# A change to a kernel

A Trainium2 kernel in Tile. Each change is traced through the code before it is run; then its result is given, and at the end why.

## The inputs

From the reference program:

~~~python
kernel_name = 'mk_recurrent_d2_jaxref_r8_d990b6'
~~~

The reference program's inputs, by name, type and shape:

~~~text
L0_attn_x: float32 [8, 1024, 128]
L0_attn_time_mix_k: float32 [1, 1, 128]
L0_attn_time_mix_v: float32 [1, 1, 128]
L0_attn_time_mix_r: float32 [1, 1, 128]
L0_attn_time_decay: float32 [16, 8]
L0_attn_time_first: float32 [16, 8]
L0_attn_Wk: float32 [128, 128]
L0_attn_Wv: float32 [128, 128]
L0_attn_Wr: float32 [128, 128]
L0_attn_Wo: float32 [128, 128]
L0_attn_ln_g: float32 [128]
L0_attn_ln_b: float32 [128]
L0_ffn_w_gate: float32 [352, 128]
L0_ffn_w_up: float32 [352, 128]
L0_ffn_w_down: float32 [128, 352]
L1_attn_Wq: float32 [1024, 128]
L1_attn_Wk: float32 [1024, 128]
L1_attn_Wv: float32 [1024, 128]
L1_attn_wq_conv: float32 [1024, 1, 4]
L1_attn_wk_conv: float32 [1024, 1, 4]
L1_attn_wv_conv: float32 [1024, 1, 4]
L1_attn_Wfa: float32 [128, 128]
L1_attn_Wfb: float32 [1024, 128]
L1_attn_Wb: float32 [8, 128]
L1_attn_Wga: float32 [128, 128]
L1_attn_Wgb: float32 [1024, 128]
L1_attn_A_log: float32 [8]
L1_attn_dt_bias: float32 [8, 128]
L1_attn_o_norm_w: float32 [128]
L1_attn_Wo: float32 [128, 1024]
L1_ffn_W1: float32 [4, 128, 512]
L1_ffn_b1: float32 [4, 512]
L1_ffn_W2: float32 [4, 512, 128]
L1_ffn_b2: float32 [4, 128]
L1_ffn_Wg: float32 [128, 4]
L1_ffn_bg: float32 [4]
~~~

## The kernel

This version passes the check below. Parts that the changes do not touch are left out, as marked.

~~~python
from contextlib import ExitStack
import concourse.bass as bass
import concourse.tile as tile
from concourse import mybir
from concourse._compat import with_exitstack
F32 = mybir.dt.float32
I32 = mybir.dt.int32
AF = mybir.ActivationFunctionType
ALU = mybir.AluOpType
AX = mybir.AxisListType
PSUM = bass.MemoryType.PSUM
DRAM = bass.MemoryType.DRAM
P = 128
NBP = 4
NC4 = 4
H = 8
LN_EPS = 1e-5
FI = 352
FCH = ((0, 128), (128, 128), (256, 96))
class K:
    def __init__(self, tc):
        self.tc = tc
        self.nc = tc.nc
    def t(self, pool, shape, tag, dt=F32):
        return pool.tile(shape, dt, name=tag, tag=tag)
def make_ident(nc, ident):
    nc.gpsimd.memset(ident, 0.0)
    nc.gpsimd.affine_select(out=ident, in_=ident, pattern=[[-1, P]], compare_op=ALU.not_equal,
                            fill=1.0, base=0, channel_multiplier=1)
def rsqrt(k, pool, v, n, tag):
    nc = k.nc
    y = k.t(pool, [P, n], tag + "_y")
    t = k.t(pool, [P, n], tag + "_nt")
    nc.vector.tensor_scalar(out=y.bitcast(I32), in0=v.bitcast(I32), scalar1=1, scalar2=None, op0=ALU.logical_shift_right)
    nc.vector.tensor_scalar(out=y.bitcast(I32), in0=y.bitcast(I32), scalar1=-1, scalar2=0x5F3759DF, op0=ALU.mult, op1=ALU.add)
    for _ in range(3):
        nc.gpsimd.tensor_tensor(out=t, in0=y, in1=y, op=ALU.mult)
        nc.gpsimd.tensor_tensor(out=t, in0=t, in1=v, op=ALU.mult)
        nc.gpsimd.tensor_scalar(out=t, in0=t, scalar1=-0.5, scalar2=1.5, op0=ALU.mult, op1=ALU.add)
        nc.gpsimd.tensor_tensor(out=y, in0=y, in1=t, op=ALU.mult)
    return y
# ... lines 42 to 60 left out
def load_weights(k, I, cst, c0, tmp, ps):
# ... lines 62 to 64 left out
    ld = nc.sync.dma_start
    def w(name, shape, src=None, eng=None, pool=None):
        a = k.t(pool or cst, shape, name)
        (eng or nc.sync).dma_start(out=a, in_=src if src is not None else I[name])
        return a
# ... lines 70 to 78 left out
    dexp = k.t(c0, [P, 1], "dexp")
    nc.scalar.activation(out=dexp, in_=td, func=AF.Exp)
    nc.vector.tensor_copy(k.decay, dexp.to_broadcast([P, 256]))
    k.tf = w("tf", [P, 1], pool=c0)
    lngb = w("lngb", [P, 2], pool=c0)
    wo = w("wo0T", [P, P], pool=c0)
# ... lines 85 to 90 left out
    k.bo0 = k.t(c0, [P, P], "bo0")
    nc.scalar.copy(k.bo0, pb[:, :P])
    nc.vector.tensor_scalar(out=wo, in0=wo, scalar1=lngb[:, 0:1], scalar2=None, op0=ALU.mult)
    pm = k.t(ps, [P, 512], "g")
    nc.tensor.matmul(pm[:, :P], lhsT=ones, rhs=wo, start=True, stop=True)
    k.wo0 = k.t(c0, [P, P], "wo0")
    nc.vector.tensor_tensor(out=k.wo0, in0=wo, in1=pm[:, :P], op=ALU.subtract)
    k.wgq = k.t(c0, [P, 2, FI], "wgq")
    for i, nm in enumerate(("wgate", "wup")):
        for o, n in FCH:
            r = k.t(tmp, [P, P], "wraw")[:n]
# ... lines 102 to 104 left out
            nc.tensor.transpose(pt[:, :n], r, k.ident[:n, :n])
            nc.scalar.copy(k.wgq[:, i, o:o + n], pt[:, :n])
    r = k.t(tmp, [P, FI], "wdraw")
    nc.sync.dma_start(out=r, in_=I["wdown"])
    quant(k, tmp, r, r, FI // 16, "wq22")
    k.wdq = k.t(c0, [P, 3, P], "wdq")
    for i, (o, n) in enumerate(FCH):
        pt = k.t(ps, [P, 512], "g")
        nc.tensor.transpose(pt[:n, :P], r[:, o:o + n], k.ident)
        nc.scalar.copy(k.wdq[:n, i, :], pt[:n, :P])
    k.cw = w("conv", [P, 2, H, 4])
    k.wfa = w("wfaT", [P, P])
    k.wfb = w("wfbT", [P, 1024])
    k.wb = w("wbT", [P, H])
    k.wga = w("wgaT", [P, P])
    al = w("alog", [P, H], I["alog"].to_broadcast([P, H]))
    k.negA = k.t(cst, [P, H], "negA")
    nc.scalar.activation(out=k.negA, in_=al, func=AF.Exp)
    nc.vector.tensor_scalar(out=k.negA, in0=k.negA, scalar1=-1.0, scalar2=None, op0=ALU.mult)
    k.dt = w("dt", [P, H])
    k.onw = w("onw", [P, 1])
# ... lines 126 to 129 left out
def value_weights(k, I, D, pool):
    nc = k.nc
    for i in range(4):
        wv = k.t(pool, [P, 256], "wv0")
        nc.sync.dma_start(out=wv, in_=I["wqkvT"][:, 2, 256 * i:256 * i + 256])
        cv = k.t(pool, [P, 4, 256], "cv0")
        nc.sync.dma_start(out=cv, in_=I["convv"][:, :, 256 * i:256 * i + 256].to_broadcast([P, 4, 256]))
        nc.vector.tensor_tensor(out=cv, in0=cv, in1=wv.unsqueeze(1).to_broadcast([P, 4, 256]), op=ALU.mult)
        nc.sync.dma_start(out=D["wv"][i], in_=cv)
def layer0(k, I, D, ctx):
    tc, nc = k.tc, k.nc
    wk = ctx.enter_context(tc.tile_pool(name="p1", bufs=2))
    st1 = ctx.enter_context(tc.tile_pool(name="p1s", bufs=2))
    ps = ctx.enter_context(tc.tile_pool(name="ps1", bufs=8, space=PSUM))
# ... lines 144 to 147 left out
    G = lambda: k.t(ps, [P, 512], "g")
    for bp in range(NBP):
        prev = None
        for c in range(NC4):
            g = bp * 4 + c
# ... lines 153 to 158 left out
            if c == 0:
                nc.vector.memset(xnT[:, :, 0:1], 0.0)
            else:
                nc.vector.tensor_copy(xnT[:, :, 0:1], prev["xnT"][:, :, 256:257])
            pt = G()
            for j in range(4):
                nc.tensor.transpose(pt[:, P * j:P * j + P], xn[:, j, :], k.ident)
            nc.scalar.copy(xnT[:, :, 1:257], pt.rearrange("p (b t) -> p b t", b=2))
            pr = []
            for i in range(3):
                q = G()
                q3 = q.rearrange("p (b t) -> p b t", b=2)
                nc.tensor.matmul(q3, lhsT=k.w0a[:, i, :], rhs=xnT[:, :, 1:257], start=True, stop=False)
                nc.tensor.matmul(q3, lhsT=k.w0b[:, i, :], rhs=xnT[:, :, 0:256], start=False, stop=True)
                pr.append(q)
            kk = k.t(wk, [P, 512], "k0")
            nc.scalar.copy(kk, pr[0])
            kv = k.t(wk, [P, 512], "kv0")
            nc.vector.tensor_tensor(out=kv, in0=pr[1], in1=kk, op=ALU.mult)
            sc = k.t(wk, [P, 2, 256], "scan")
            for b in range(2):
                nc.vector.tensor_tensor_scan(
                    out=sc[:, b, :], data0=k.decay, data1=kv[:, 256 * b:256 * b + 256],
                    initial=0.0 if c == 0 else prev["scan"][:, b, 255:256], op0=ALU.mult, op1=ALU.add)
            o = k.t(wk, [P, 512], "o0")
            nc.vector.scalar_tensor_tensor(out=kv, in0=kv, scalar=k.tf[:, 0:1], in1=sc.rearrange("p b t -> p (b t)"),
                                           op0=ALU.mult, op1=ALU.add)
            nc.vector.tensor_tensor(out=o, in0=kv, in1=pr[2], op=ALU.mult)
            prev = {"xnT": xnT, "scan": sc}
            po = G()
# ... lines 189 to 191 left out
            vo = k.t(st1, [P, 4], "vo")
            nc.vector.tensor_scalar(out=vo, in0=mv[:, :, 1], scalar1=LN_EPS, scalar2=None, op0=ALU.add)
            rs = rsqrt(k, st1, vo, 4, "rso")
            pw = G()
# ... lines 196 to 205 left out
            xqT = k.t(wk, [P, 512], "xqT")
            nc.scalar.copy(xqT, px)
            h = k.t(wk, [P, 4, FI], "h0")
            for j in range(4):
                pg, pu = G(), G()
                nc.tensor.matmul(pg[:, :FI], lhsT=xqT[:, P * j:P * j + P], rhs=k.wgq[:, 0, :], start=True, stop=True)
                nc.tensor.matmul(pu[:, :FI], lhsT=xqT[:, P * j:P * j + P], rhs=k.wgq[:, 1, :], start=True, stop=True)
                nc.scalar.activation(out=h[:, j, :], in_=pg[:, :FI], func=AF.Silu)
                nc.vector.tensor_tensor(out=h[:, j, :], in0=h[:, j, :], in1=pu[:, :FI], op=ALU.mult)
            hv = h.rearrange("p j f -> p (j f)")
            quant(k, wk, hv, hv, 4 * FI // 16, "qh")
            hT = k.t(wk, [P, 4, 3, P], "hT")
            for j in range(4):
                ph = G()
                for i, (f, n) in enumerate(FCH):
                    nc.tensor.transpose(ph[:n, P * i:P * i + P], h[:, j, f:f + n], k.ident)
                nc.scalar.copy(hT[:, j, 0:2, :], ph[:, 0:256].rearrange("p (i t) -> p i t", i=2))
                nc.scalar.copy(hT[:96, j, 2, :], ph[:96, 256:384])
            pd = G()
            for j in range(4):
                for i, (f, n) in enumerate(FCH):
                    nc.tensor.matmul(pd[:, P * j:P * j + P], lhsT=hT[:n, j, i, :], rhs=k.wdq[:n, i, :],
                                     start=(i == 0), stop=(i == 2))
            gg = k.t(wk, [P, 512], "g0")
            nc.scalar.activation(out=gg, in_=pd, func=AF.Silu)
            sv = s.rearrange("p j c -> p (j c)")
            nc.vector.tensor_mul(gg, gg, sv)
            x2 = k.t(wk, [P, 4, P], "x2")
            nc.vector.tensor_tensor(out=x2.rearrange("p j c -> p (j c)"), in0=gg,
                                    in1=xg.rearrange("p j c -> p (j c)"), op=ALU.add)
            nc.sync.dma_start(out=D["x2"][g], in_=x2)
            xn2 = layernorm(k, st1, wk, x2, "ln2")
            pt = G()
            for j in range(4):
                nc.tensor.transpose(pt[:, P * j:P * j + P], xn2[:, j, :], k.ident)
            xp = k.t(wk, [P, 2, 256], "xp1")
            nc.scalar.copy(xp.rearrange("p b t -> p (b t)"), pt)
            nc.sync.dma_start(out=D["xTp"][:, 2 * bp:2 * bp + 2, 3 + 256 * c:3 + 256 * c + 256], in_=xp)
def stats(k, pool, srcs, tag):
    nc = k.nc
    n = len(srcs)
    st = k.t(pool, [P, n, 6], tag + "_st")
    mv = k.t(pool, [P, n, 2], tag + "_mv")
    for j, s in enumerate(srcs):
        nc.vector.bn_stats(out=st[:, j, :], in_=s)
        nc.vector.bn_aggr(out=mv[:, j, :], in_=st[:, j, :])
    return mv
def layernorm(k, pool, wk, x, tag):
    nc = k.nc
    mv = stats(k, pool, [x[:, j, :] for j in range(4)], tag)
    v = k.t(pool, [P, 4], tag + "_v")
    nc.vector.tensor_scalar(out=v, in0=mv[:, :, 1], scalar1=LN_EPS, scalar2=None, op0=ALU.add)
    rs = rsqrt(k, pool, v, 4, tag)
    xn = k.t(wk, [P, 4, P], tag + "_xn")
    for j in range(4):
        nc.vector.tensor_scalar(out=xn[:, j, :], in0=x[:, j, :], scalar1=mv[:, j, 0:1], scalar2=rs[:, j:j + 1],
                                op0=ALU.subtract, op1=ALU.mult)
    return xn
def view(a, off, dims):
    return bass.AP(tensor=a.tensor, offset=a.offset + off, ap=[a.ap[0], *dims])
class Attn:
    def __init__(self, k, I, D, out, ctx):
        self.k, self.I, self.D, self.out = k, I, D, out
        tc, nc = k.tc, k.nc
        E = ctx.enter_context
        pool = lambda name, bufs, **kw: E(tc.tile_pool(name=name, bufs=bufs, **kw))
        self.sb = pool("sb", 1)
        self.pj = pool("pj", 1, space=PSUM)
        self.lv = pool("lv", 2, space=PSUM)
        self.gp = pool("gp", 4, space=PSUM)
        self.dr = pool("dr2", 2, space=DRAM)
        self.S = [self.t([P, H, P], "S%d" % b) for b in range(2)]
        self.vf = [self.t([P, 8, P], "vf%d" % i) for i in range(2)]
        self.af = [self.t([P, 8, P], "af%d" % i) for i in range(2)]
        self.vt = self.t([P, 8, 64], "vt")
        self.vb = self.t([P, 1024], "vb")
        self.U = self.t([P, 1024], "U")
        for a in self.vf + self.af + [self.vt, self.vb, self.U]:
            nc.gpsimd.memset(a, 0.0)
        nc.gpsimd.memset(self.vb[:, 0:1024:33], 1.0)
        self.nv = 0
        self.last = None
    def t(self, shape, tag, bufs=1):
        return self.sb.tile(shape, F32, name=tag, tag=tag, bufs=bufs)
    def G(self):
        return self.k.t(self.gp, [P, 512], "g")
    def tab(self, inst):
        if self.last is not None:
            self.k.tc.add_manual_dep(inst.ins, self.last.name,
                                     mybir.DependencyInfo(mybir.DependencyClass.NoSync, mybir.DependencyReason.DATA),
                                     reason="table order")
        self.last = inst.ins
    def run(self, batches):
        nx = self.prep(batches[0])
        for i in range(4):
            self.keys(nx, i)
            self.decays(nx, i)
            self.levels(nx, i)
        self.solve(nx)
        for n, g in enumerate(batches):
            cur, nx = nx, None
            if n + 1 < len(batches):
                nx = self.prep(batches[n + 1])
            for i in range(4):
                self.merge(cur, i)
                self.values(cur, i)
                if nx:
                    self.keys(nx, i)
                self.state(cur, i)
                if nx:
                    self.decays(nx, i)
                    self.levels(nx, i)
                self.output(cur, i)
            if nx:
                self.solve(nx)
            self.experts(cur)
    def prep(self, g):
        k, nc = self.k, self.k.nc
        bp, c = g // 4, g % 4
        B = {"g": g}
        xp = B["xp"] = self.t([P, 2, 260], "xp", 2)
        nc.sync.dma_start(out=xp, in_=self.D["xTp"][:, 2 * bp:2 * bp + 2, 256 * c:256 * c + 260])
        fa = B["fa"] = self.t([P, 512], "fa")
        pf = self.G()
        nc.tensor.matmul(pf.rearrange("p (b t) -> p b t", b=2), lhsT=k.wfa, rhs=xp[:, :, 4:260], start=True, stop=True)
        nc.scalar.copy(fa, pf)
        pb = self.G()
        for j in range(4):
            nc.tensor.matmul(pb[:, 8 * j:8 * j + 8], lhsT=self.tok(xp, j), rhs=k.wb, start=True, stop=True)
        be = B["beta"] = self.t([P, 4, H], "beta", 2)
        bv = be.rearrange("p j h -> p (j h)")
        self.tab(nc.scalar.activation(out=bv, in_=pb[:, :32], func=AF.Sigmoid))
        B["ssk"] = self.t([P, H, 4], "ssk", 2)
        B["ssq"] = self.t([P, H, 4], "ssq", 2)
        dt = lambda shape, tag: self.k.t(self.dr, shape, tag)
        B["dM"] = dt([4, 8, 4, 32, 162], "dM")
        B["dB"] = dt([4, P, 8, 96], "dB")
        B["dK"] = dt([4, P, 8, P], "dK")
        B["pairs"] = [{} for _ in range(4)]
        return B
    @staticmethod
    def tok(xp, j, shift=0):
        o = 3 - shift + P * (j % 2)
        return xp[:, j // 2, o:o + P]
    def keys(self, B, i):
        k, nc = self.k, self.k.nc
        V = nc.vector
        r = B["pairs"][i]
        F = r["F"] = self.t([P, 2, 2, 512], "F", 5)
        M = r["M"] = self.t([P, 8, 162], "M")
        w2 = self.t([P, 2, 256], "wqk", 2)
        nc.sync.dma_start(out=w2, in_=self.I["wqkvT"][:, 0:2, 256 * i:256 * i + 256])
        for hl in range(2):
            h = 2 * i + hl
            for n in range(2):
                q = 1 - n
                pp = k.t(self.pj, [P, 2, 512], "pj")
                for b in range(2):
                    nc.tensor.matmul(pp[:, b, :259], lhsT=w2[:, q, P * hl:P * hl + P], rhs=B["xp"][:, b, 0:259], start=True, stop=True)
                yt = self.t([P, 512], "y", 3)
                y = yt.rearrange("p (b t) -> p b t", b=2)
                w = k.cw[:, q, h, :]
                nc.scalar.activation(out=y, in_=pp[:, :, 3:259], func=AF.Copy, scale=w[:, 3:4])
                for j in range(3):
                    V.scalar_tensor_tensor(out=y, in0=pp[:, :, j:j + 256], scalar=w[:, j:j + 1], in1=y, op0=ALU.mult, op1=ALU.add)
                self.tab(nc.scalar.activation(out=F[:, n, hl, :], in_=yt, func=AF.Silu))
        for hl in range(2):
            h = 2 * i + hl
            pk, pq = self.G(), self.G()
            for j in range(4):
                cs = slice(P * j, P * j + P)
                nc.tensor.transpose(pk[:, cs], F[:, 0, hl, cs], k.ident)
                nc.tensor.transpose(pq[:, cs], F[:, 1, hl, cs], k.ident)
            kn = self.t([P, 512], "kn")
            nc.scalar.copy(kn, pk)
            jk = self.t([P, P], "junk")
            jd = self.t([P, P], "junkd")
            for j in range(4):
                cs = slice(P * j, P * j + P)
                nc.scalar.activation(out=jk, in_=pk[:, cs], func=AF.Square, accum_out=B["ssk"][:, h, j:j + 1])
                nc.scalar.activation(out=jk, in_=pq[:, cs], func=AF.Square, accum_out=B["ssq"][:, h, j:j + 1])
                V.scalar_tensor_tensor(out=jd, in0=pq[:, cs], scalar=1.0, in1=kn[:, cs], op0=ALU.mult,
                                       op1=ALU.mult, accum_out=M[:, 4 * hl + j, 161:162])
        v = self.t([P, 8], "kv_v", 2)
        V.tensor_scalar(out=v, in0=B["ssk"][:, 2 * i:2 * i + 2, :].rearrange("p h j -> p (h j)"), scalar1=128e-6,
                        scalar2=None, op0=ALU.add)
        rv = self.t([P, 8], "kv_r", 2)
        V.reciprocal(rv, v)
        V.tensor_tensor(out=M[:, :, 80].rearrange("p (h j) -> p h j", h=2), in0=rv.rearrange("p (h j) -> p h j", h=2),
                        in1=B["beta"][:, :, 2 * i:2 * i + 2].rearrange("p j h -> p h j"), op=ALU.mult)
        y = rsqrt(k, self.sb, v, 8, "kv")
        ik = r["ik"] = self.t([P, 8], "ik", 5)
        nc.gpsimd.tensor_tensor(out=ik, in0=y, in1=v, op=ALU.mult)
    def decays(self, B, i):
        k, nc = self.k, self.k.nc
        V = nc.vector
        r = B["pairs"][i]
        a = r["a"] = self.t([P, 1024], "a", 2)
        RR = self.t([P, 1024], "R")
        EE = r["KB"] = self.t([P, 1024], "KB", 2)
        first = True
        for hl in range(2):
            h = 2 * i + hl
            cs = slice(512 * hl, 512 * hl + 512)
            pz = self.G()
            nc.tensor.matmul(pz, lhsT=k.wfb[:, P * h:P * h + P], rhs=B["fa"], start=True, stop=True)
            dt = k.dt[:, h:h + 1]
            nc.scalar.activation(out=EE[:, cs], in_=pz, func=AF.Abs, bias=dt)
            nc.scalar.activation(out=RR[:, cs], in_=pz, func=AF.Relu, bias=dt)
        self.tab(nc.scalar.activation(out=EE, in_=EE, func=AF.Exp, scale=-1.0))
        self.tab(nc.scalar.activation(out=a, in_=EE, func=AF.Ln, bias=1.0))
        V.tensor_add(RR, RR, a)
        V.tensor_scalar(out=a, in0=EE, scalar1=1.0, scalar2=-1.0, op0=ALU.add, op1=ALU.add)
        V.tensor_sub(EE, EE, a)
        V.tensor_add(RR, RR, EE)
        for hl in range(2):
            h = 2 * i + hl
            cs = slice(512 * hl, 512 * hl + 512)
            self.tab(nc.scalar.activation(out=a[:, cs], in_=RR[:, cs], func=AF.Exp, scale=k.negA[:, h:h + 1]))
    def levels(self, B, i):
        k, nc = self.k, self.k.nc
        V = nc.vector
        r = B["pairs"][i]
        F, M, tot = r["F"], r["M"], r["a"]
        KB = r["KB"]
        A = self.t([P, 8, 96], "A")
        V.tensor_tensor(out=KB, in0=F[:, 0].rearrange("p h t -> p (h t)"), in1=tot, op=ALU.mult)
        Fm = F.rearrange("p i h t -> p i (h t)")
        for l in range(7):
            hh = 1 << l
            if l % 2 == 0:
                la = k.t(self.lv, [P, 512], "lv")
            for u in range(8):
                o = la[:, 256 * (l % 2) + 32 * u:256 * (l % 2) + 32 * u + 32]
# ... lines 440 to 445 left out
                else:
                    if l == 6:
                        o = la[:, 64 * u:64 * u + 64]
                    for b in range(0, P, 2 * hh):
                        L = slice(P * u + b, P * u + b + hh)
                        R = slice(P * u + b + hh, P * u + b + 2 * hh)
# ... lines 452 to 460 left out
            V.tensor_tensor(out=Kl, in0=Kl, in1=tr.unsqueeze(2).to_broadcast([P, nb, hh]), op=ALU.mult)
            nt = self.t([P, nb], "tot%d" % l, 5 if l == 6 else 1)
            V.tensor_tensor(out=nt, in0=tl, in1=tr, op=ALU.mult)
            tot = nt
            if l % 2 == 1:
                lv = la.rearrange("p (l u i e) -> p i l u e", l=2, u=8, i=2)
                for q in range(2):
                    o = 81 * q + 16 * (l - 1)
                    if l < 5:
                        nc.scalar.copy(M[:, :, o:o + 32].rearrange("p u (l e) -> p l u e", l=2), lv[:, q])
                    else:
                        nc.scalar.copy(M[:, :, o:o + 16], lv[:, q, 0])
            if l == 5:
                nc.scalar.copy(A[:, :, 0:32], la[:, 256:512].rearrange("p (u e) -> p u e", u=8))
            if l == 6:
                nc.scalar.copy(A[:, :, 32:96], la.rearrange("p (u e) -> p u e", u=8))
        r["gam"] = tot
        for qd in range(4):
            nc.sync.dma_start(out=B["dM"][i, :, qd].rearrange("u s e -> s u e"), in_=M[32 * qd:32 * qd + 32])
        nc.sync.dma_start(out=B["dB"][i], in_=A)
        kb = self.t([P, 8, P], "kbw")
        for hl in range(2):
            pk = self.G()
            for j in range(4):
                nc.tensor.transpose(pk[:, P * j:P * j + P], KB[:, 512 * hl + P * j:512 * hl + P * j + P], k.ident)
            nc.scalar.copy(kb[:, 4 * hl:4 * hl + 4, :], pk.rearrange("p (u d) -> p u d", u=4))
        nc.sync.dma_start(out=B["dK"][i], in_=kb)
    def solve(self, B):
        k, nc = self.k, self.k.nc
        V = nc.vector
        dM = B["dM"].rearrange("i u q s e -> (i u q) s e")
        U, vb = self.U, self.vb
        w = self.t([P, 32], "w")
        wn = self.t([P, 32], "wn")
        U3, vb3 = U.rearrange("p (a b) -> p a b", a=32), vb.rearrange("p (a b) -> p a b", a=32)
        for q in (1, 0):
            for half in range(2):
                pk = self.t([P, 16 * 81], "pk")
                nc.sync.dma_start(out=pk.rearrange("p (s e) -> p s e", s=16), in_=dM[:, 16 * half:16 * half + 16, 81 * q:81 * q + 81])
                o = 16 * half
                if q == 0:
                    nc.scalar.copy(w[:, o:o + 16], pk[:, 80:16 * 81:81])
                    nc.scalar.mul(wn[:, o:o + 16], w[:, o:o + 16], -1.0)
                else:
                    nc.scalar.copy(U[:, 33 * o:33 * o + 16 * 33 - 32:33], pk[:, 80:16 * 81:81])
                for l in range(5):
                    hh = 1 << l
                    nb = max(8 // hh, 1)
                    if l == 4 and half == 1:
                        continue
                    src = view(pk, 16 * l + (8 if half and l < 4 else 0), [[2 * hh * 81 + hh, nb], [81, hh], [1, hh]])
                    dst = view(U, 33 * o + hh, [[2 * hh * 32 + 2 * hh, nb], [32, hh], [1, hh]])
                    if q == 0:
                        V.tensor_tensor(out=dst, in0=src, in1=view(wn, o, [[2 * hh, nb], [1, hh], [0, hh]]), op=ALU.mult)
                    else:
                        nc.scalar.copy(dst, src)
            if q == 1:
                B["dA"] = k.t(self.dr, [4, 8, 4, 32, 32], "dA")
# ... lines 519 to 525 left out
        Z = self.t([P, 256], "Z")
# ... lines 527 to 548 left out
        V.tensor_tensor(out=U3, in0=vb3, in1=w.unsqueeze(1).to_broadcast([P, 32, 32]), op=ALU.mult)
        vt = self.t([P, 1024], "tmp")
        nc.scalar.copy(vt.rearrange("p (b a) -> p a b", a=32), U3)
        for nm, src in (("dV", U), ("dT", vt)):
            B[nm] = k.t(self.dr, [4, 8, 4, 32, 32], nm)
            nc.sync.dma_start(out=B[nm].rearrange("i u q s t -> (i u q) (s t)"), in_=src)
    def merge(self, B, i):
        k, nc = self.k, self.k.nc
        r = B["pairs"][i]
        vf, af, vt = self.vf[self.nv % 2], self.af[self.nv % 2], self.vt
        self.nv += 1
        r["vf"], r["af"] = vf, af
        kb = r["kb"] = self.t([P, 8, P], "kb", 2)
        nc.sync.dma_start(out=kb, in_=B["dK"][i])
        AK = self.t([P, 8, 96], "AK")
        nc.sync.dma_start(out=AK, in_=B["dB"][i])
        nc.sync.dma_start(out=af[0:64, :, 64:128], in_=B["dB"][i, 0:64, :, 32:96])
        for b in (0, 64):
            nc.sync.dma_start(out=af[b:b + 32, :, b + 32:b + 64], in_=B["dB"][i, b:b + 32, :, 0:32])
        for qd in range(4):
            rows = slice(32 * qd, 32 * qd + 32)
            nc.sync.dma_start(out=vf[rows, :, rows], in_=B["dV"][i, :, qd].rearrange("u s t -> s u t"))
            nc.sync.dma_start(out=af[rows, :, rows], in_=B["dA"][i, :, qd].rearrange("u s t -> s u t"))
            if qd < 3:
                cs = slice(32, 64) if qd == 1 else slice(0, 32)
                nc.sync.dma_start(out=vt[rows, :, cs], in_=B["dT"][i, :, qd].rearrange("u s t -> s u t"))
        fs = self.t([P, 8, 32], "fs")
        pf = self.G()
        for b in (0, 64):
            L, R = slice(b, b + 32), slice(b + 32, b + 64)
            for u in range(8):
                nc.tensor.matmul(pf[L, 32 * u:32 * u + 32], lhsT=AK[R, u, 0:32], rhs=vf[R, u, R], start=True, stop=True,
                                 tile_position=(b + 32, b))
            nc.scalar.mul(fs[L], pf[L, 0:256].rearrange("p (u t) -> p u t", u=8), -1.0)
        for b in (0, 64):
            L, R = slice(b, b + 32), slice(b + 32, b + 64)
            for u in range(8):
                nc.tensor.matmul(pf[L, 256 + 32 * u:288 + 32 * u], lhsT=vt[L, u, 0:32], rhs=fs[L, u, :], start=True, stop=True,
                                 tile_position=(b, b))
            nc.scalar.copy(vf[L, :, R], pf[L, 256:512].rearrange("p (u t) -> p u t", u=8))
        pt = self.G()
        L, R = slice(0, 32), slice(32, 64)
        for u in range(8):
            nc.tensor.matmul(pt[R, 32 * u:32 * u + 32], lhsT=fs[L, u, :], rhs=vt[L, u, 0:32], start=True, stop=True,
                             tile_position=(0, 32))
        nc.scalar.copy(vt[R, :, 0:32], pt[R, 0:256].rearrange("p (u t) -> p u t", u=8))
        L, R = slice(0, 64), slice(64, 128)
        f2 = self.t([P, 8, 64], "f2")
        pf = self.G()
        for u in range(8):
            nc.tensor.matmul(pf[L, 64 * u:64 * u + 64], lhsT=AK[R, u, 32:96], rhs=vf[R, u, R], start=True, stop=True,
                             tile_position=(64, 0))
        nc.scalar.mul(f2[L], pf[L].rearrange("p (u t) -> p u t", u=8), -1.0)
        pf = self.G()
        for u in range(8):
            nc.tensor.matmul(pf[L, 64 * u:64 * u + 64], lhsT=vt[L, u, :], rhs=f2[L, u, :], start=True, stop=True,
                             tile_position=(0, 0))
        nc.scalar.copy(vf[L, :, R], pf[L].rearrange("p (u t) -> p u t", u=8))
    def values(self, B, i):
        k, nc = self.k, self.k.nc
        wv = self.t([P, 4, 256], "wv")
        nc.sync.dma_start(out=wv, in_=self.D["wv"][i])
        vN = B["pairs"][i]["vN"] = self.t([P, 2, 2, 2, P], "vN", 2)
        for c in range(2):
            pv = self.G()
            for b in range(2):
                for j in range(4):
                    nc.tensor.matmul(pv[:, 256 * b:256 * b + 256], lhsT=self.tok(B["xp"], 2 * b + c, 3 - j), rhs=wv[:, j, :],
                                     start=(j == 0), stop=(j == 3))
            self.tab(nc.scalar.activation(out=vN[:, c].rearrange("p b h d -> p (b h d)"), in_=pv, func=AF.Silu))
    def state(self, B, i):
        k, nc = self.k, self.k.nc
        V = nc.vector
        r = B["pairs"][i]
        F, kb, vN, vf, af = r["F"], r["kb"], r["vN"], r["vf"], r["af"]
        if i == 0 and B["g"] % 4 == 0:
            for s in self.S:
                nc.gpsimd.memset(s, 0.0)
        so = r["so"] = self.t([P, 2, 2, 2], "so", 2)
        jk = self.t([P, P], "junk")
        Q = [(b, hl, slice(P * (2 * b + hl), P * (2 * b + hl) + P)) for b in range(2) for hl in range(2)]
        for c in range(2):
            cols = lambda q, hl, b: F[:, q, hl, P * (2 * b + c):P * (2 * b + c) + P]
            pr = self.G()
            for b, hl, cs in Q:
                nc.tensor.matmul(pr[:, cs], lhsT=cols(0, hl, b), rhs=self.S[b][:, 2 * i + hl, :], start=True, stop=True)
            rr = self.t([P, 512], "rr", 2)
            for b, hl, cs in Q:
                u = 4 * hl + 2 * b + c
                V.scalar_tensor_tensor(out=rr[:, cs], in0=vN[:, c, b, hl, :], scalar=r["ik"][:, u:u + 1], in1=pr[:, cs],
                                       op0=ALU.mult, op1=ALU.subtract)
            pu = self.G()
            for b, hl, cs in Q:
                nc.tensor.matmul(pu[:, cs], lhsT=vf[:, 4 * hl + 2 * b + c, :], rhs=rr[:, cs], start=True, stop=True)
            u = self.t([P, 512], "u", 2)
            nc.scalar.copy(u, pu)
            pq = self.G()
            for b, hl, cs in Q:
                nc.tensor.matmul(pq[:, cs], lhsT=cols(1, hl, b), rhs=self.S[b][:, 2 * i + hl, :], start=True, stop=False)
                nc.tensor.matmul(pq[:, cs], lhsT=af[:, 4 * hl + 2 * b + c, :], rhs=u[:, cs], start=False, stop=True)
            pS = self.G()
            for b, hl, cs in Q:
                nc.tensor.matmul(pS[:, cs], lhsT=kb[:, 4 * hl + 2 * b + c, :], rhs=u[:, cs], start=True, stop=True)
            for b, hl, cs in Q:
                S = self.S[b][:, 2 * i + hl, :]
                n = 4 * hl + 2 * b + c
                V.scalar_tensor_tensor(out=S, in0=S, scalar=r["gam"][:, n:n + 1], in1=pS[:, cs], op0=ALU.mult, op1=ALU.add)
            nc.scalar.copy(vN[:, c].rearrange("p b h d -> p (b h d)"), pq)
            for b, hl, cs in Q:
                nc.scalar.activation(out=jk, in_=vN[:, c, b, hl, :], func=AF.Square, accum_out=so[:, hl, b, c:c + 1])
    def output(self, B, i):
        k, nc = self.k, self.k.nc
        V = nc.vector
        r = B["pairs"][i]
        o, so = r["vN"], r["so"]
        if i == 0:
            ga = B["ga"] = self.t([P, 512], "ga")
            pg = self.G()
            nc.tensor.matmul(pg.rearrange("p (b t) -> p b t", b=2), lhsT=k.wga, rhs=B["xp"][:, :, 3:259], start=True, stop=True)
            nc.scalar.copy(ga, pg)
            B["s1"] = self.t([P, 512], "s1")
        wgb = self.t([P, 256], "wgb")
        nc.sync.dma_start(out=wgb, in_=self.I["wgbT"][:, 256 * i:256 * i + 256])
        wo = self.t([P, 2, P], "wo")
        nc.sync.dma_start(out=wo, in_=self.I["wo1T"][:, 2 * i:2 * i + 2, :])
        nc.gpsimd.tensor_scalar(out=wo, in0=wo, scalar1=k.onw[:, 0:1], scalar2=None, op0=ALU.mult)
        v = self.t([P, 8], "ov", 2)
        nc.gpsimd.tensor_scalar(out=v, in0=B["ssq"][:, 2 * i:2 * i + 2, :].rearrange("p h j -> p (h j)"), scalar1=128e-5 * P,
                                scalar2=16384e-11 * P, op0=ALU.mult, op1=ALU.add)
        nc.gpsimd.tensor_tensor(out=v, in0=v, in1=so.rearrange("p h b c -> p (h b c)"), op=ALU.add)
        nc.gpsimd.tensor_scalar(out=v, in0=v, scalar1=1.0 / P, scalar2=None, op0=ALU.mult)
        y = rsqrt(k, self.sb, v, 8, "oy")
        pw = self.G()
        for c in range(2):
            pg = self.G()
            for b in range(2):
                nc.tensor.matmul(pg[:, 256 * b:256 * b + 256], lhsT=B["ga"][:, P * (2 * b + c):P * (2 * b + c) + P], rhs=wgb,
                                 start=True, stop=True)
            sg = self.t([P, 512], "sg", 2)
            self.tab(nc.scalar.activation(out=sg, in_=pg, func=AF.Sigmoid))
            pt = self.G()
            for b in range(2):
                for hl in range(2):
                    cs = slice(P * (2 * b + hl), P * (2 * b + hl) + P)
                    n = 4 * hl + 2 * b + c
                    V.scalar_tensor_tensor(out=sg[:, cs], in0=o[:, c, b, hl, :], scalar=y[:, n:n + 1], in1=sg[:, cs],
                                           op0=ALU.mult, op1=ALU.mult)
                    nc.tensor.transpose(pt[:, cs], sg[:, cs], k.ident)
            oT = self.t([P, 512], "oT")
            nc.scalar.copy(oT, pt)
            for b in range(2):
                j = 2 * b + c
                for hl in range(2):
                    nc.tensor.matmul(pw[:, P * j:P * j + P], lhsT=oT[:, P * (2 * b + hl):P * (2 * b + hl) + P], rhs=wo[:, hl, :],
                                     start=(hl == 0), stop=(hl == 1))
        if i == 0:
            nc.scalar.copy(B["s1"], pw)
        else:
            V.tensor_tensor(out=B["s1"], in0=B["s1"], in1=pw, op=ALU.add)
    def experts(self, B):
        k, nc = self.k, self.k.nc
        V = nc.vector
        xp = B["xp"]
        pl = self.G()
        for j in range(4):
            nc.tensor.matmul(pl[:, 4 * j:4 * j + 4], lhsT=self.tok(xp, j), rhs=k.wg, start=True, stop=True)
        lg = self.t([P, 4, 4], "lg")
        V.tensor_tensor(out=lg, in0=pl[:, 0:16].rearrange("p (j e) -> p j e", j=4),
                        in1=k.bg.unsqueeze(1).to_broadcast([P, 4, 4]), op=ALU.add)
        mx = self.t([P, 4], "mx")
        V.tensor_reduce(out=mx, in_=lg, axis=AX.X, op=ALU.max)
        oh = self.t([P, 4, 4], "oh")
        V.tensor_tensor(out=oh, in0=lg, in1=mx.unsqueeze(2).to_broadcast([P, 4, 4]), op=ALU.is_equal)
        free = self.t([P, 4], "free")
        V.tensor_scalar(out=free, in0=oh[:, :, 0], scalar1=-1.0, scalar2=1.0, op0=ALU.mult, op1=ALU.add)
        for e in range(1, 4):
            V.tensor_tensor(out=oh[:, :, e], in0=oh[:, :, e], in1=free, op=ALU.mult)
            if e < 3:
                V.tensor_tensor(out=free, in0=free, in1=oh[:, :, e], op=ALU.subtract)
        acc = self.t([P, 512], "acc")
        po, pb = self.G(), self.G()
        ohT = self.t([4, 512], "ohT")
        for j in range(4):
            nc.tensor.transpose(po[:4, P * j:P * j + P], oh[:, j, :], k.ident)
        nc.scalar.copy(ohT, po[:4, :])
        for j in range(4):
            nc.tensor.matmul(pb[:, P * j:P * j + P], lhsT=ohT[:, P * j:P * j + P], rhs=k.b2, start=True, stop=True)
        nc.scalar.copy(acc, pb)
        for e in range(4):
            w1 = self.t([P, 512], "w1")
            nc.sync.dma_start(out=w1, in_=self.I["w1"][e])
            w2 = self.t([P, 4, P], "w2")
            nc.sync.dma_start(out=w2, in_=self.I["w2"][e].rearrange("(b p) d -> p b d", p=P))
            for b in range(2):
                hT = []
                for f in range(4):
                    ph = self.G()
                    nc.tensor.matmul(ph[:, :256], lhsT=w1[:, P * f:P * f + P], rhs=xp[:, b, 3:259], start=True, stop=True)
                    hf = self.t([P, 256], "hf", 4)
                    self.tab(nc.scalar.activation(out=hf, in_=ph[:, :256], func=AF.Gelu, bias=k.b1[:, e, f:f + 1]))
                    hT.append(hf)
                py = self.G()
                for j in range(2):
                    for f in range(4):
                        nc.tensor.matmul(py[:, P * j:P * j + P], lhsT=hT[f][:, P * j:P * j + P], rhs=w2[:, f, :],
                                         start=(f == 0), stop=(f == 3))
                for j in range(2):
                    cs = slice(256 * b + P * j, 256 * b + P * j + P)
                    V.scalar_tensor_tensor(out=acc[:, cs], in0=py[:, P * j:P * j + P], scalar=oh[:, 2 * b + j, e:e + 1],
                                           in1=acc[:, cs], op0=ALU.mult, op1=ALU.add)
        self.tab(nc.scalar.activation(out=acc, in_=acc, func=AF.Silu))
        x2 = self.t([P, 512], "x2i")
        nc.sync.dma_start(out=x2, in_=self.D["x2"][B["g"]].rearrange("p j c -> p (j c)"))
        V.tensor_mul(acc, acc, B["s1"])
        V.tensor_add(acc, acc, x2)
        bp, c = B["g"] // 4, B["g"] % 4
        for b in range(2):
            nc.sync.dma_start(out=self.out[2 * bp + b, 256 * c:256 * c + 256, :].rearrange("(j t) c -> t j c", t=P),
                              in_=acc[:, 256 * b:256 * b + 256].rearrange("p (j c) -> p j c", j=2))
@with_exitstack
def tile_recurrent_d2(ctx, tc, I, out, debug=None):
    k = K(tc)
    E = ctx.enter_context
    cst = E(tc.tile_pool(name="cst", bufs=1))
    dr = E(tc.tile_pool(name="dr", bufs=1, space=DRAM))
    D = {"x2": k.t(dr, [16, P, 4, P], "dx2"), "wv": k.t(dr, [4, P, 4, 256], "dwv"), "xTp": k.t(dr, [P, 8, 1028], "dxTp")}
    with ExitStack() as c1:
        c0 = c1.enter_context(tc.tile_pool(name="c0", bufs=1))
        with tc.tile_pool(name="tmp", bufs=2) as tmp, tc.tile_pool(name="ps0", bufs=2, space=PSUM) as ps:
# ... lines 778 to 783 left out
_OUTS = [((8, 1024, 128), "float32")]
def lay(inputs):
# ... lines 786 to 800 left out
    d["wfaT"], d["wfbT"], d["wbT"] = c(g["L1_attn_Wfa"].T), c(g["L1_attn_Wfb"].T), c(g["L1_attn_Wb"].T)
    d["wgaT"], d["wgbT"] = c(g["L1_attn_Wga"].T), c(g["L1_attn_Wgb"].T)
    d["alog"] = g["L1_attn_A_log"].reshape(1, 8)
    d["dt"] = c(g["L1_attn_dt_bias"].T)
    d["onw"] = g["L1_attn_o_norm_w"].reshape(128, 1)
    d["wo1T"] = c(g["L1_attn_Wo"].reshape(128, 8, 128).transpose(2, 1, 0))
    d["w1"], d["w2"], d["b2"] = g["L1_ffn_W1"], g["L1_ffn_W2"], g["L1_ffn_b2"]
    d["b1"] = c(g["L1_ffn_b1"].reshape(4, 4, 128).transpose(2, 0, 1))
    d["wg"], d["bg"] = g["L1_ffn_Wg"], g["L1_ffn_bg"].reshape(1, 4)
    return d
def kernel(**inputs):
    import concourse.bacc as _bacc
    from concourse.bass_utils import run_bass_kernel_spmd as _run
    nc = _bacc.Bacc("TRN2", target_bir_lowering=False, num_devices=1)
    arrays, I = {}, {}
    for name, a in lay(inputs).items():
        arrays[f"in_{name}_dram"] = a
        I[name] = nc.dram_tensor(f"in_{name}_dram", a.shape, mybir.dt.from_np(a.dtype), kind="ExternalInput").ap()
    shape, dtype = _OUTS[0]
    out = nc.dram_tensor("out_0_dram", shape, F32, kind="ExternalOutput").ap()
    with tile.TileContext(nc) as tc:
        tile_recurrent_d2(tc, I, out)
    r = _run(nc, [arrays], core_ids=[0])
    return r.results[0]["out_0_dram"]
~~~

## The check

Each version is built for the chip and then run in the instruction-level simulator with its race detector on. The run must end, and the outputs must be finite and agree with the reference within bounds. A version can fail by a data race, a semaphore race, a deadlock, NaN or inf, wrong values, a read of memory that it has not written, or a refusal by the build. The simulator fills memory that was never written with NaN and refuses most reads of bytes that still belong to an earlier tile. Tile gives a tile its slot at its first write; tiles of one tag take their slots in the order in which the code first writes them, while other ready work may be reordered; a deadlock over slots is found when the kernel is built. The race detector takes semaphore waits and drains, with what follows from them, as order. Queue order serves between TensorE's matmuls and transposes, except in the row-tile case below; on another engine it does not order a compute instruction's write after an earlier compute instruction's read, whatever the distance. It also counts as data races, when nothing orders them, two engines on one PSUM bank and 32-partition quadrant, reads included; two matmuls from different row tiles of one tiling mode into one bank and quadrant; and two Pool instructions in which different Q7 cores both read or both write the same 16 partitions, the cores being counted from each operand's start partition. A wait on an engine's compute instruction covers its earlier compute instructions. Most reads of SBUF or PSUM bytes last written under another tensor's name are refused, padding included.

## Change 1, to the kernel above

~~~diff
--- before.py
+++ after.py
@@ -272,7 +272,8 @@
         self.sb = pool("sb", 1)
         self.pj = pool("pj", 1, space=PSUM)
         self.lv = pool("lv", 2, space=PSUM)
-        self.gp = pool("gp", 4, space=PSUM)
+        self.gp = pool("gp", 2, space=PSUM)
+        self.st = pool("st", 2, space=PSUM)
         self.dr = pool("dr2", 2, space=DRAM)
         self.S = [self.t([P, H, P], "S%d" % b) for b in range(2)]
         self.vf = [self.t([P, 8, P], "vf%d" % i) for i in range(2)]
@@ -289,6 +290,8 @@
         return self.sb.tile(shape, F32, name=tag, tag=tag, bufs=bufs)
     def G(self):
         return self.k.t(self.gp, [P, 512], "g")
+    def Q(self):
+        return self.k.t(self.st, [P, 512], "q")
     def tab(self, inst):
         if self.last is not None:
             self.k.tc.add_manual_dep(inst.ins, self.last.name,
@@ -296,34 +299,46 @@
                                      reason="table order")
         self.last = inst.ins
     def run(self, batches):
-        nx = self.prep(batches[0])
-        for i in range(4):
-            self.keys(nx, i)
-            self.decays(nx, i)
-            self.levels(nx, i)
-        self.solve(nx)
-        for n, g in enumerate(batches):
-            cur, nx = nx, None
-            if n + 1 < len(batches):
-                nx = self.prep(batches[n + 1])
-            for i in range(4):
-                self.merge(cur, i)
-                self.values(cur, i)
-                if nx:
-                    self.keys(nx, i)
+        todo = [(n, i) for n in range(len(batches)) for i in range(4)]
+        Bs = {}
+        def batch(n):
+            if n not in Bs:
+                Bs[n] = self.prep(batches[n])
+            return Bs[n]
+        self.decays(batch(0), 0)
+        self.keys(batch(0), 0)
+        for m, (n, i) in enumerate([(-1, i) for i in range(4)] + todo):
+            cur = Bs.get(n)
+            if cur:
+                self.gates(cur, i)
                 self.state(cur, i)
-                if nx:
-                    self.decays(nx, i)
-                    self.levels(nx, i)
+            nxt = todo[m] if m < len(todo) else None
+            if nxt:
+                self.levels(batch(nxt[0]), nxt[1])
+            nx2 = todo[m + 1] if m + 1 < len(todo) else None
+            if nx2:
+                self.decays(batch(nx2[0]), nx2[1])
+            if cur and i < 3:
+                self.values(cur, i + 1)
+            if nx2:
+                self.keys(batch(nx2[0]), nx2[1])
+            if cur:
+                if i < 3:
+                    self.merge(cur, i + 1)
                 self.output(cur, i)
-            if nx:
-                self.solve(nx)
-            self.experts(cur)
+            if i == 3:
+                if n + 1 in Bs:
+                    self.solve(Bs[n + 1])
+                if cur:
+                    self.experts(cur)
+                if n + 1 in Bs:
+                    self.merge(Bs[n + 1], 0)
+                    self.values(Bs[n + 1], 0)
     def prep(self, g):
         k, nc = self.k, self.k.nc
         bp, c = g // 4, g % 4
         B = {"g": g}
-        xp = B["xp"] = self.t([P, 2, 260], "xp", 2)
+        xp = B["xp"] = self.t([P, 2, 260], "xp", 3)
         nc.sync.dma_start(out=xp, in_=self.D["xTp"][:, 2 * bp:2 * bp + 2, 256 * c:256 * c + 260])
         fa = B["fa"] = self.t([P, 512], "fa")
         pf = self.G()
@@ -332,11 +347,11 @@
         pb = self.G()
         for j in range(4):
             nc.tensor.matmul(pb[:, 8 * j:8 * j + 8], lhsT=self.tok(xp, j), rhs=k.wb, start=True, stop=True)
-        be = B["beta"] = self.t([P, 4, H], "beta", 2)
+        be = B["beta"] = self.t([P, 4, H], "beta", 3)
         bv = be.rearrange("p j h -> p (j h)")
         self.tab(nc.scalar.activation(out=bv, in_=pb[:, :32], func=AF.Sigmoid))
-        B["ssk"] = self.t([P, H, 4], "ssk", 2)
-        B["ssq"] = self.t([P, H, 4], "ssq", 2)
+        B["ssk"] = self.t([P, H, 4], "ssk", 3)
+        B["ssq"] = self.t([P, H, 4], "ssq", 3)
         dt = lambda shape, tag: self.k.t(self.dr, shape, tag)
         B["dM"] = dt([4, 8, 4, 32, 162], "dM")
         B["dB"] = dt([4, P, 8, 96], "dB")
@@ -371,12 +386,13 @@
                 self.tab(nc.scalar.activation(out=F[:, n, hl, :], in_=yt, func=AF.Silu))
         for hl in range(2):
             h = 2 * i + hl
-            pk, pq = self.G(), self.G()
+            pp = k.t(self.pj, [P, 2, 512], "pj")
+            pk, pq = pp[:, 0, :], pp[:, 1, :]
             for j in range(4):
                 cs = slice(P * j, P * j + P)
                 nc.tensor.transpose(pk[:, cs], F[:, 0, hl, cs], k.ident)
                 nc.tensor.transpose(pq[:, cs], F[:, 1, hl, cs], k.ident)
-            kn = self.t([P, 512], "kn")
+            kn = self.t([P, 512], "y", 3)
             nc.scalar.copy(kn, pk)
             jk = self.t([P, P], "junk")
             jd = self.t([P, P], "junkd")
@@ -480,7 +496,7 @@
         nc.sync.dma_start(out=B["dB"][i], in_=A)
         kb = self.t([P, 8, P], "kbw")
         for hl in range(2):
-            pk = self.G()
+            pk = k.t(self.lv, [P, 512], "lv")
             for j in range(4):
                 nc.tensor.transpose(pk[:, P * j:P * j + P], KB[:, 512 * hl + P * j:512 * hl + P * j + P], k.ident)
             nc.scalar.copy(kb[:, 4 * hl:4 * hl + 4, :], pk.rearrange("p (u d) -> p u d", u=4))
@@ -629,7 +645,7 @@
         Q = [(b, hl, slice(P * (2 * b + hl), P * (2 * b + hl) + P)) for b in range(2) for hl in range(2)]
         for c in range(2):
             cols = lambda q, hl, b: F[:, q, hl, P * (2 * b + c):P * (2 * b + c) + P]
-            pr = self.G()
+            pr = self.Q()
             for b, hl, cs in Q:
                 nc.tensor.matmul(pr[:, cs], lhsT=cols(0, hl, b), rhs=self.S[b][:, 2 * i + hl, :], start=True, stop=True)
             rr = self.t([P, 512], "rr", 2)
@@ -637,16 +653,16 @@
                 u = 4 * hl + 2 * b + c
                 V.scalar_tensor_tensor(out=rr[:, cs], in0=vN[:, c, b, hl, :], scalar=r["ik"][:, u:u + 1], in1=pr[:, cs],
                                        op0=ALU.mult, op1=ALU.subtract)
-            pu = self.G()
+            pu = self.Q()
             for b, hl, cs in Q:
                 nc.tensor.matmul(pu[:, cs], lhsT=vf[:, 4 * hl + 2 * b + c, :], rhs=rr[:, cs], start=True, stop=True)
             u = self.t([P, 512], "u", 2)
             nc.scalar.copy(u, pu)
-            pq = self.G()
+            pq = self.Q()
             for b, hl, cs in Q:
                 nc.tensor.matmul(pq[:, cs], lhsT=cols(1, hl, b), rhs=self.S[b][:, 2 * i + hl, :], start=True, stop=False)
                 nc.tensor.matmul(pq[:, cs], lhsT=af[:, 4 * hl + 2 * b + c, :], rhs=u[:, cs], start=False, stop=True)
-            pS = self.G()
+            pS = self.Q()
             for b, hl, cs in Q:
                 nc.tensor.matmul(pS[:, cs], lhsT=kb[:, 4 * hl + 2 * b + c, :], rhs=u[:, cs], start=True, stop=True)
             for b, hl, cs in Q:
@@ -656,19 +672,31 @@
             nc.scalar.copy(vN[:, c].rearrange("p b h d -> p (b h d)"), pq)
             for b, hl, cs in Q:
                 nc.scalar.activation(out=jk, in_=vN[:, c, b, hl, :], func=AF.Square, accum_out=so[:, hl, b, c:c + 1])
-    def output(self, B, i):
-        k, nc = self.k, self.k.nc
-        V = nc.vector
-        r = B["pairs"][i]
-        o, so = r["vN"], r["so"]
+    def gates(self, B, i):
+        k, nc = self.k, self.k.nc
         if i == 0:
             ga = B["ga"] = self.t([P, 512], "ga")
             pg = self.G()
             nc.tensor.matmul(pg.rearrange("p (b t) -> p b t", b=2), lhsT=k.wga, rhs=B["xp"][:, :, 3:259], start=True, stop=True)
             nc.scalar.copy(ga, pg)
-            B["s1"] = self.t([P, 512], "s1")
         wgb = self.t([P, 256], "wgb")
         nc.sync.dma_start(out=wgb, in_=self.I["wgbT"][:, 256 * i:256 * i + 256])
+        B["pairs"][i]["sg"] = []
+        for c in range(2):
+            pg = self.G()
+            for b in range(2):
+                nc.tensor.matmul(pg[:, 256 * b:256 * b + 256], lhsT=B["ga"][:, P * (2 * b + c):P * (2 * b + c) + P], rhs=wgb,
+                                 start=True, stop=True)
+            sg = self.t([P, 512], "sg", 2)
+            self.tab(nc.scalar.activation(out=sg, in_=pg, func=AF.Sigmoid))
+            B["pairs"][i]["sg"].append(sg)
+    def output(self, B, i):
+        k, nc = self.k, self.k.nc
+        V = nc.vector
+        r = B["pairs"][i]
+        o, so = r["vN"], r["so"]
+        if i == 0:
+            B["s1"] = self.t([P, 512], "s1")
         wo = self.t([P, 2, P], "wo")
         nc.sync.dma_start(out=wo, in_=self.I["wo1T"][:, 2 * i:2 * i + 2, :])
         nc.gpsimd.tensor_scalar(out=wo, in0=wo, scalar1=k.onw[:, 0:1], scalar2=None, op0=ALU.mult)
@@ -680,12 +708,7 @@
         y = rsqrt(k, self.sb, v, 8, "oy")
         pw = self.G()
         for c in range(2):
-            pg = self.G()
-            for b in range(2):
-                nc.tensor.matmul(pg[:, 256 * b:256 * b + 256], lhsT=B["ga"][:, P * (2 * b + c):P * (2 * b + c) + P], rhs=wgb,
-                                 start=True, stop=True)
-            sg = self.t([P, 512], "sg", 2)
-            self.tab(nc.scalar.activation(out=sg, in_=pg, func=AF.Sigmoid))
+            sg = r["sg"][c]
             pt = self.G()
             for b in range(2):
                 for hl in range(2):
@@ -747,7 +770,7 @@
                     hf = self.t([P, 256], "hf", 4)
                     self.tab(nc.scalar.activation(out=hf, in_=ph[:, :256], func=AF.Gelu, bias=k.b1[:, e, f:f + 1]))
                     hT.append(hf)
-                py = self.G()
+                py = self.Q()
                 for j in range(2):
                     for f in range(4):
                         nc.tensor.matmul(py[:, P * j:P * j + P], lhsT=hT[f][:, P * j:P * j + P], rhs=w2[:, f, :],
@@ -757,7 +780,7 @@
                     V.scalar_tensor_tensor(out=acc[:, cs], in0=py[:, P * j:P * j + P], scalar=oh[:, 2 * b + j, e:e + 1],
                                            in1=acc[:, cs], op0=ALU.mult, op1=ALU.add)
         self.tab(nc.scalar.activation(out=acc, in_=acc, func=AF.Silu))
-        x2 = self.t([P, 512], "x2i")
+        x2 = self.t([P, 512], "w1")
         nc.sync.dma_start(out=x2, in_=self.D["x2"][B["g"]].rearrange("p j c -> p (j c)"))
         V.tensor_mul(acc, acc, B["s1"])
         V.tensor_add(acc, acc, x2)
~~~

### Trace

1. The diff, hunk by hunk:
 - Pools: `gp` 4→2, new `st` with 2 PSUM bufs, and `Q()` with tag "q".
 - `run`: new order of prep, decays, keys, levels, gates, state, values, merge, output, solve, experts.
 - `prep`: `xp`, `beta`, `ssk`, `ssq` go from 2 to 3 bufs.
 - `keys`: `pk`, `pq` become halves of a "pj" tile, and `kn` moves to tag "y" (3).
 - `levels`: the `kbw` transposes go into tag "lv".
 - `state`: `pr`, `pu`, `pq`, `pS` come from `Q()`.
 - `gates` is new: `ga`, `wgb` and two sigmoided `sg` tiles, taken out of `output`, which now reads `r["sg"][c]`.
 - `experts`: `py` from `Q()`, `x2` under tag "w1".

2. Space. PSUM: "pj" `[P, 2, 512]` fp32 is 2 banks, `lv` 2, `gp` 2, `st` 2, so 8 of 8. SBUF: `xp` adds 2080 B, `beta`, `ssk`, `ssq` 128 B each, 2464 B in all; the tags "kn" and "x2i" drop 4096 B. The total falls.

3. The order in `run`. Before the loop: prep(0), decays(0,0), keys(0,0).
 - m=0: `cur` None; levels(0,0), decays(0,1), keys(0,1).
 - m=3: levels(0,3), prep(1), decays(1,0), keys(1,0), solve(0), merge(0,0), values(0,0).
 - m=4, (0,0): gates, state(0,0), levels(1,0), decays(1,1), values(0,1), keys(1,1), merge(0,1), output(0,0).
 - m=7, (0,3): gates, state, levels(1,3), prep(2), decays(2,0), keys(2,0), output(0,3), solve(1), experts(0), merge(1,0), values(1,0).
 - Last m: `nxt` and `nx2` are None and `n + 1 in Bs` is false; output and experts run alone.
 Each state has its merge, values, keys and levels before it. Each solve follows the four levels of its batch. No producer is missing.

4. Does "F" (5) overflow? After m=3 the live ones are (0,0)–(0,3) and (1,0): five. At m=4 state(0,0) ends the first before keys(1,1) writes the sixth. At m=7 state(0,3) precedes keys(2,0), leaving (1,0)–(1,3) plus the new one. "ik" follows keys likewise. "tot6" holds four after m=3, and state(0,0) frees one before levels(1,0). All fit.

5. The single and double buffers of the producer side. "M" (1): keys(0,1) writes it after levels(0,0) issued its `dM` DMAs, so the slot's release precedes in code. "a" and "KB" (2): decays(0,1) comes after levels(0,0). "fa" (1): prep(1) follows decays(0,3) of m=2; prep(2) at m=7 follows decays(1,3) of m=6. No tile waits on a later reader.

6. Three batches overlap at m=7: `xp` of batch 0 is still needed by experts(0), batch 1 by its coming values, batch 2 by keys(2,0). Likewise `ssq` of batch 0 is read in output(0,3) after keys(2,0) writes batch 2's. For `xp` three bufs are needed, and both tags are given three. For the DRAM tiles with 2 bufs, `prep` only calls `tile()`; `dM`, `dB`, `dK` of batch 2 are first written by levels(2,0) at m=8. solve(0) read `dM` at m=3 and merge(0,3) read `dB`, `dK` at m=6. `dA`, `dV`, `dT` of batch 2 come at m=11, long after merge(0,3).

7. The consumer side. "vN" (2): values(0,1) at m=4 takes the second slot, while output(0,0) still reads the first; values(0,2) at m=5 follows output(0,0). "kb" (2) and the alternating `vf`/`af`: merge(0,1) uses set 1 while state(0,0) used set 0; merge(0,2) comes after state(0,1). `vt`, "AK", "fs" are used within a merge. "so" (2) closes in the same m.

8. "sg" (2): gates(0,1) writes two at m=5, after output(0,0) has read both. `ga` is rewritten by gates(1,0) at m=8, after gates(0,3). "s1" is first written in output(n,0), after experts(n-1). `gates` uses `k`, `nc`, `B`, `self` and `i`; no undefined name.

9. Can two "g" slots deadlock? `output`: `pw = self.G()` comes early, but the first write counts. Order: pt(c=0), then pw after the `oT` copy has read pt, then pt(c=1) in pt0's slot. Two live at most. `merge`: pf, pt, pf, pf; the third needs the first, whose last reader is the vf copy before pt. `experts`: pl, po, pb; pb takes pl's slot after `lg`, then each `ph` ends with its Gelu. `decays`, `prep`, `values`, `gates` end each tile promptly. Whether solve's left-out lines take `G()` is not shown.

10. Two "q" slots in `state`: pr is read into `rr` before pu; pq takes pr's slot; pS takes pu's after `u`. The pS matmul needs `kb` and `u`, not pq, so pq's late copy does not block it. For c=1 pr waits for pq's copy and pu waits for pS's updates, both earlier in the code. In `experts` `py` is read before the next but one is written. The `tab` chain runs in the same code order, so it closes no cycle.

11. "pj" in `keys`: the fifth tile is written only after the fourth's three V reads. Its transposes fill columns 0:512 of each bank, and later conv tiles write 0:259 and read at most 0:259, so no stale column is read. Does ACT Square on `pq` meet the V product on the same bank? The Trainium skill says any two engines on one bank and quadrant collide, V and ACT reads included; Tile serializes same-bank pairs within a tensor, and both accesses belong to the one `pp`. Closed.

12. `kn` in "y": y0,y1,y2,y3 sit in slots 0,1,2,0; kn takes 1 and 2. Does the ACT write of kn(0) race with the ACT Silu read of y1? `copy(kn, pk)` waits for transposes that read F, which wait for the Silu writing `F[:, 0, 0]`, the later use of that slot's data (hl=0, n=1 writes `F[:, 1, 0]`, transposed into the other bank of the same `pp`); and as kn(0)'s first write it waits for the last read of the y tile whose slot it takes. So a semaphore path covers it. The next y write over a kn waits for V's read.

13. "lv": la0, la2, la4, la6 in slots 0,1,0,1, then pk in 0 and 1. la4 ends with the copies at l=5 and la6 with the `A` copy, before the pk writes. Each pk fills all 512 columns, partitions 0:128. The level matmuls are partly left out; a column they left unwritten would already be stale from the earlier la in that slot, under another tile.

14. `x2` in "w1": the DMA follows the e=3 matmuls reading w1, and `[P, 512]` matches. Both DVE multiplies read SBUF from partition 0. Closed.

15. No fault is found. The riskiest access is the pt(c=1) write in `output` with only two "g" slots; it is closed by `nc.scalar.copy(oT, pt)` before pw's first matmul. What remains is solve's unseen lines. The forecast is a pass.

Verdict before the run: it passes the check (chance of passing: 86 in 100).

### Result

The version passed the check.

## Why change 1 passed

A near version deadlocked:

~~~text
DeadlockException: Deadlock detected!
Tile xp_8727 (needed by I-8728, InstDMACopy from kernel.py::342) is waiting for a slot of tag 'xp' (without tag= or offset=, a tile's tag is its name) of pool 'sb' (bufs=2); all of that tag's slots are held by xp_4388, xp_6010.
Tile w1_9129 (needed by I-9130, InstDMACopy from kernel.py::762) is waiting for a slot of tag 'w1' (without tag= or offset=, a tile's tag is its name) of pool 'sb' (bufs=1); all of that tag's slots are held by w1_9071.
[cut]
~~~

From that version to this one:

~~~diff
--- before.py
+++ after.py
@@ -339,5 +339,5 @@
         bp, c = g // 4, g % 4
         B = {"g": g}
-        xp = B["xp"] = self.t([P, 2, 260], "xp", 2)
+        xp = B["xp"] = self.t([P, 2, 260], "xp", 3)
         nc.sync.dma_start(out=xp, in_=self.D["xTp"][:, 2 * bp:2 * bp + 2, 256 * c:256 * c + 260])
         fa = B["fa"] = self.t([P, 512], "fa")
@@ -348,9 +348,9 @@
         for j in range(4):
             nc.tensor.matmul(pb[:, 8 * j:8 * j + 8], lhsT=self.tok(xp, j), rhs=k.wb, start=True, stop=True)
-        be = B["beta"] = self.t([P, 4, H], "beta", 2)
+        be = B["beta"] = self.t([P, 4, H], "beta", 3)
         bv = be.rearrange("p j h -> p (j h)")
         self.tab(nc.scalar.activation(out=bv, in_=pb[:, :32], func=AF.Sigmoid))
-        B["ssk"] = self.t([P, H, 4], "ssk", 2)
-        B["ssq"] = self.t([P, H, 4], "ssq", 2)
+        B["ssk"] = self.t([P, H, 4], "ssk", 3)
+        B["ssq"] = self.t([P, H, 4], "ssq", 3)
         dt = lambda shape, tag: self.k.t(self.dr, shape, tag)
         B["dM"] = dt([4, 8, 4, 32, 162], "dM")
@@ -393,5 +393,5 @@
                 nc.tensor.transpose(pk[:, cs], F[:, 0, hl, cs], k.ident)
                 nc.tensor.transpose(pq[:, cs], F[:, 1, hl, cs], k.ident)
-            kn = self.t([P, 512], "kn")
+            kn = self.t([P, 512], "y", 3)
             nc.scalar.copy(kn, pk)
             jk = self.t([P, P], "junk")
@@ -781,5 +781,5 @@
                                            in1=acc[:, cs], op0=ALU.mult, op1=ALU.add)
         self.tab(nc.scalar.activation(out=acc, in_=acc, func=AF.Silu))
-        x2 = self.t([P, 512], "x2i")
+        x2 = self.t([P, 512], "w1")
         nc.sync.dma_start(out=x2, in_=self.D["x2"][B["g"]].rearrange("p j c -> p (j c)"))
         V.tensor_mul(acc, acc, B["s1"])
~~~

The place most likely to break is m=7. In one pass `run` calls `self.decays(batch(nx2[0]), nx2[1])`, whose `batch` runs `prep` for batch 2. Only afterwards, in code order, comes `self.experts(cur)` for batch 0, which reads that batch's `xp` in its gate and `w1` matmuls. Batch 1's `xp` is also live, since values(1,0) reads it still later. Three tiles therefore overlap, and `xp = B["xp"] = self.t([P, 2, 260], "xp", 3)` gives three slots.

The near version shows what that number prevents. With 2 bufs its message reads: xp_8727 waits for a slot of tag 'xp' (bufs=2), all held by xp_4388 and xp_6010. These are likely the tiles of batches 2, 0 and 1. The first `xp` can be released only by experts(0), which stands after the blocked write. Tiles of one tag are first written in code order, and the `tab` chain also puts batch 2's Sigmoid ahead of the experts' Gelu. The waiting w1_9129 likely belongs to those experts; the cut message does not show its link.

`ssq` has the same overlap, because output(0,3) reads batch 0's after keys(2,0) writes batch 2's; the same hunk pair gives it 3.

On a chip. No chip run of this version is shown, and a pass in the simulator leaves that open.

The trace in hindsight. The forecast was right. Step 6 decided it: batches 0, 1 and 2 overlap at m=7 and three bufs are given, where the near version deadlocked with two. Step 2 recounts: 2+2+2+2 banks; 2080 + 3·128 = 2464 B added, 4096 B dropped.

Step 12 is false at "the later use of that slot's data": in hl=0, y0 and y1 are used, hl=1 gives y2 and y3, so slot 1's last Silu is y1's, writing `F[:, 1, 0]`; y3 in slot 0 is not kn(0)'s concern. Its parenthesis names the right write, and the conclusion holds because kn(0)'s first write waits for the last read of y1, whose slot it takes.

Two slips change nothing. Step 3 says that at the last m output and experts run alone, but `cur` is set there, so gates and state run too. Step 14 speaks of two DVE multiplies, but the second is `V.tensor_add(acc, acc, x2)`.

Step 9 left solve's hidden lines open and step 13 the hidden level matmuls; the pass settles both for the build and simulator.

To carry over. When a software-pipelined loop prefetches the next batch before the current one's last reader, count the batches live at the changeover for every per-batch tag, and compare that count with its bufs.
